# A change to a kernel

A Trainium2 kernel in raw Bass. Each change is traced through the code before it is run; then its result is given, and at the end why.

## The inputs

The reference program's inputs, by name, type and shape:

~~~text
L0_attn_x: float32 [4, 1024, 128]
L0_attn_Wq: float32 [128, 128]
L0_attn_Wk: float32 [128, 128]
L0_attn_Wv: float32 [128, 128]
L0_attn_Wf1: float32 [128, 8]
L0_attn_Wf2: float32 [8, 128]
L0_attn_Wg: float32 [128, 16]
L0_attn_Wo1: float32 [128, 8]
L0_attn_Wo2: float32 [8, 128]
L0_attn_ln_w: float32 [128]
L0_attn_Wout: float32 [128, 128]
L0_ffn_w_router: float32 [16, 128]
L0_ffn_gate_up_proj: float32 [16, 128, 512]
L0_ffn_down_proj: float32 [16, 256, 128]
L0_ffn_w_gate: float32 [256, 128]
L0_ffn_w_up: float32 [256, 128]
L0_ffn_w_down: float32 [128, 256]
~~~

## The kernel

This version passes the check below. Parts that the changes do not touch are left out, as marked.

~~~python
import numpy as np
import concourse.bass as bass
from concourse import mybir
from contextlib import ExitStack
F32 = mybir.dt.float32
I32 = mybir.dt.int32
U32 = mybir.dt.uint32
ALU = mybir.AluOpType
ACT = mybir.ActivationFunctionType
AX = mybir.AxisListType
B, N, D = 4, 1024, 128
H = 16
HD = D // H
C = 32
P = 128
NOUT = (N + 2) // 3
L2 = -(-NOUT // C)
# ... lines 18 to 20 left out
NT = L1 + L2
# ... lines 22 to 24 left out
E, F = 16, 256
COLS = P * HD
HALF = COLS // 2
# ... lines 28 to 77 left out
FF, Y, K, PP, VV = range(5)
HEAD = AT["diag8"][1]
GROUPS = [(L1 - 1, L1)]
GROUPS += [(max(hi - 4, 0), hi) for hi in range(L1 - 1, 0, -4)]
GROUPS += [(max(hi - 4, L1), hi) for hi in range(NT, L1, -4)]
QGROUPS = [(4 * g, min(4 * g + 4, L2)) for g in range(-(-L2 // 4))]
OGROUPS = [(4 * g, 4 * g + 4) for g in range((L2 - 3) // 4)] + [(L2 - 3, L2 - 1), (L2 - 1, L2)]
NG, NQ, NO = len(GROUPS), len(QGROUPS), len(OGROUPS)
def tile_of(step):
    return L1 - 1 - step if step < L1 else L1 + NT - 1 - step
# ... lines 88 to 142 stand in the diff
def ports():
    count, at = [0] * 8, {}
    def put(kind, n, b):
        at[kind, n] = (b, count[b])
        count[b] += 1
    for kind, n, b in FIRST:
        put(kind, n, b)
    first = list(count)
    for k, (kind, n) in enumerate(u for i in range(NT) for u in uses(i)):
# ... lines 152 to 156 left out
def build(nc, a, out, xs, ys, scr):
    ctx = ExitStack()
    with ctx:
        def sb(name, shape, dt=F32):
            return ctx.enter_context(nc.sbuf_tensor(name, shape, dt))
        def sem(name):
            return ctx.enter_context(nc.semaphore(name))
        V, S, G, T = nc.vector, nc.scalar, nc.gpsimd, nc.tensor
# ... lines 165 to 186 left out
        rks = early[:, late0 + OTHERS.n * D:late0 + OTHERS.n * D + HALF]
# ... lines 188 to 196 left out
        ch_o = early[:, 0:HD * C * 4].rearrange("p (i c v) -> p i c v", i=HD, c=C)
        PIECE = HALF // (HD * HD)
        ENDS = (0, C // 2, C - 4, C)
        PIECE_AT = max(i for i in range(NT) for kind, n in uses(i) if kind == "rk") + 2
# ... lines 201 to 225 left out
        rk = sb("rk", [P, NT * H])
# ... lines 227 to 238 left out
                                               sem("s_rows_zeroed"))
        s_filled = [sem(f"s_filled{b}") for b in range(8)]
        s_taken = [sem(f"s_taken{b}") for b in range(8)]
# ... lines 242 to 256 stand in the diff
        s_var, s_sd2, s_rs2, s_at, s_x1 = sem("s_var"), sem("s_std2"), sem("s_rstd2"), sem("s_at"), sem("s_x1")
        gu = steps[:].rearrange("p a b c -> p (a b c)")[:, 0:E * 2 * F]
        dw = steps[:].rearrange("p a b c -> p (a b c)")[:, E * 2 * F:E * 3 * F]
# ... lines 260 to 272 left out
        late = [early[:, ch_end + j * D:ch_end + (j + 1) * D] for j in range(OTHERS.n)]
        for t in (MIXED, OTHERS):
            q = {}
            fb[t.name] = q
            if t is OTHERS:
# ... lines 278 to 280 left out
                q["rows"] = late
                q["shared"] = late
# ... lines 283 to 302 left out
            for name in ("mx", "mw", "slot"):
# ... lines 304 to 314 left out
        ch_t = [r.rearrange("p (c i j) -> p c i j", c=PIECE, i=HD) for r in (rks, wnat_all[:, 0:HALF])]
# ... lines 316 to 327 left out
        left = steps[:].rearrange("p a b c -> p (a b c)")[:, E * 3 * F:L1 * 5 * P]
# ... lines 329 to 336 left out
        e_sg = rk[:].rearrange("p (u d) -> p u d", u=U)
        e_h, e_hT = sb("e_h", [P, U, F]), sb("e_hT", [P, U, F])
        xnT = [e_h[:].rearrange("p u f -> p (u f)"), e_hT[:].rearrange("p u f -> p (u f)")]
        yk_at = e_y[:].rearrange("p b u d -> p (b u d)")
# ... lines 341 to 373 left out
        SETS = (OTHERS, MIXED)
        AHEAD = 14
        VAR_HALF = OGROUPS[1][1]
# ... lines 377 to 383 stand in the diff
        block = ctx.enter_context(nc.Block())
        ORDER = [s for lo, hi in GROUPS for s in range(lo, hi)]
        LN_BATCH = [5, 21]
        def ln_batch(n):
            at = ORDER.index(GROUPS[n][0])
# ... lines 389 to 391 left out
        def wide_of(n):
            lo, hi = GROUPS[n]
            return (hi - lo) * P
        def tiles3(ap, n):
            return ap[:, 0:wide_of(n)].rearrange("p (s x) -> p s x", x=P)
        def taken(kind, n):
            b, k = PORT[kind, n]
            return s_taken[b], k + 1
        def slot(lo, hi, k):
            return steps[:, lo:hi, k, :]
        def cols(ap, lo, hi):
# ... lines 403 to 425 left out
        def pairs_in_out(engine, run):
# ... lines 427 to 434 left out
            def pair(i, k, ahead):
                if ahead > 2:
# ... lines 437 to 444 left out
        def _(sp):
# ... lines 446 to 449 left out
            first, third = GROUPS[1][0], GROUPS[2][0]
# ... lines 451 to 481 left out
            for m, (lo, hi) in enumerate(GROUPS):
                if m < EARLY:
                    sp.wait_ge(s_xn, sum(hi - lo for lo, hi in GROUPS[:m + 1]))
                else:
                    sp.wait_ge(s_xna, sum(hi - lo for lo, hi in GROUPS[EARLY:m + 1]))
# ... lines 487 to 494 left out
            sp.wait_ge(s_xst, 16 * B * NG)
# ... lines 496 to 519 left out
            for r in (0, 1):
# ... lines 521 to 532 left out
                sp.dma_start(scr["m"][r].rearrange("(b p) x -> p b x", p=P),
                             state[:].rearrange("p a (b x) -> p (a b) x", b=B // 2)).then_inc(s_mout, 16)
                sp.wait_ge(s_mout, 16 * (r + 1))
# ... lines 536 to 544 left out
                sp.dma_start(scr["b"][r].rearrange("(b p) x -> p b x", p=P),
                             sums if r else b_out.rearrange("p (b x) -> p b x", b=B)).then_inc(s_bout, 16)
                sp.wait_ge(s_bout, 16 * (r + 1))
# ... lines 548 to 606 left out
        def _(act):
# ... lines 608 to 621 left out
            def row_std(b):
                q = fb[MIXED.name]
                lo, hi, sums = b_out_of(b)
                act.wait_ge(s_fmv, hi)
                S.activation(q["rstd"][:, lo:hi], q["mv"][:, lo:hi, 1], ACT.Sqrt, bias=eps[:]).then_inc(s_fsd, 1)
# ... lines 627 to 636 left out
            def norm(n):
                lo, hi = GROUPS[n]
                act.wait_ge(s_lns, ln_batch(n))
                for s in range(lo, hi):
                    at = ORDER.index(s)
                    S.activation(xr[s], xr[s], ACT.Identity, bias=shift[:, at:at + 1],
                                 scale=rstd[:, at:at + 1]).then_inc(s_xna, 1)
            def evict(kind, n, dst, func=ACT.Copy, cols=HALF, rows=P):
                b, k = PORT[kind, n]
                act.wait_ge(s_filled[b], k + 1)
                src = bank[b][0:rows, 0:cols]
                S.activation(dst, src, func).then_inc(s_taken[b], 1)
            def evict_slot(kind, n, k, func):
                lo, hi = GROUPS[n]
                b, at = PORT[kind, n]
                act.wait_ge(s_filled[b], at + 1)
                S.activation(slot(lo, hi, k), tiles3(bank[b], n), func).then_inc(s_taken[b], 1)
            def k_square(n):
                lo, hi = GROUPS[n]
                act.wait_ge(*taken("K", n))
                S.activation(slot(lo, hi, PP), slot(lo, hi, K), ACT.Square).then_inc(s_sq, 1)
            def k_norm(n):
                lo, hi = GROUPS[n]
                evict("squares", n, rk[:, lo * H:hi * H], ACT.Sqrt, (hi - lo) * H)
            def spread_rk(n):
                lo, hi = GROUPS[n]
                act.wait_ge(s_rk, n + 1)
# ... lines 664 to 669 stand in the diff
            def front(i):
                for kind, n in uses(i):
                    if kind == "xT":
                        evict(kind, n, xnT[n % 2][:, 0:wide_of(n)], cols=wide_of(n))
                    if kind == "K":
                        evict_slot(kind, n, K, ACT.Silu)
# ... lines 676 to 678 left out
                    if kind == "Q":
                        lo, hi = GROUPS[n]
                        evict(kind, n, qT[:, (lo - L1) * P:(hi - L1) * P], ACT.Silu, wide_of(n))
                    if kind == "G":
                        evict_slot(kind, n, Y, ACT.Sigmoid)
                    if kind == "F":
# ... lines 685 to 690 stand in the diff
                        evict(kind, n, wT_rest, cols=2 * P + E)
                    if kind == "xaT":
                        lo, hi = QGROUPS[n]
                        evict(kind, n, gateT[:, lo * P:hi * P], cols=(hi - lo) * P)
                    if kind == "gate":
                        lo, hi = QGROUPS[n]
                        evict(kind, n, gateT[:, lo * P:hi * P], ACT.Sigmoid, (hi - lo) * P)
                    if kind == "rowsT":
                        lo, hi = OTHERS.groups[n]
                        evict(kind, n, xT_route(n), cols=(hi - lo) * P)
                    if kind == "logits":
                        lo, hi = OTHERS.groups[n]
                        evict(kind, n, fb[OTHERS.name]["lg"][:, lo * E:hi * E], cols=(hi - lo) * E)
                    if kind == "ranks":
                        evict(kind, n, fb[OTHERS.name]["lg"], cols=OTHERS.n * E)
                    if kind == "woT":
                        evict(kind, n, woutT, cols=P)
                        act.wait_ge(s_wl, 32)
                        S.activation(wide_out[:, 0:D], wout[:], ACT.Copy, scale=lnw[:]).then_inc(s_wx, 1)
                    if kind == "woR":
# ... lines 711 to 713 left out
                    if kind == "woC":
                        evict(kind, n, wide_out[:], cols=D + E)
                    if kind == "xmT":
                        lo, hi = QGROUPS[n]
                        evict(kind, n, wnat_all[:, 0:(hi - lo) * P], cols=(hi - lo) * P)
                    if kind == "xmL":
                        lo, hi = QGROUPS[n]
                        evict(kind, n, lg_x[:, lo * E:hi * E], cols=(hi - lo) * E)
                    if kind == "totals":
# ... lines 723 to 737 left out
            evict("xT", 0, xnT[0][:, 0:wide_of(0)], cols=wide_of(0))
            evict_slot("K", 0, K, ACT.Silu)
            k_square(0)
            evict("low", 0, wlowT[:].rearrange("p a b -> p (a b)"), cols=2 * P, rows=HD)
            evict("xT", 1, xnT[1][:, 0:wide_of(1)], cols=wide_of(1))
            evict_slot("K", 1, K, ACT.Silu)
            k_square(1)
            S.activation(warm[:, 3:4], eps[:], ACT.Sqrt)
            evict("wfo", 0, wfo[:].rearrange("p a b -> p (a b)"), cols=2 * P)
# ... lines 747 to 749 left out
            evict_slot("G", 0, Y, ACT.Sigmoid)
            spread_rk(0)
            evict_slot("F", 0, FF, ACT.Sigmoid)
            spread_rk(1)
            evict_slot("G", 1, Y, ACT.Sigmoid)
            evict_slot("F", 1, FF, ACT.Sigmoid)
            evict_slot("V", 0, VV, ACT.Silu)
            evict_slot("V", 1, VV, ACT.Silu)
            evict("xT", 2, xnT[0][:, 0:wide_of(2)], cols=wide_of(2))
            def scaled_rows(t, lo, hi):
# ... lines 760 to 762 left out
                for j in range(lo, min(hi, t.n)):
                    if t is OTHERS and j == 4 * HALF // D:
                        act.wait_ge(s_mout, 32)
                    S.activation(q["scaled"][j], q["shared"][j], ACT.Copy, scale=q["score"][:, j:j + 1]).then_inc(s_sc, 1)
            def states_out(k):
                lo, hi = ENDS[k:k + 2]
                act.wait_ge(s_ca, C + 1 + hi)
                S.activation(ch_o[:, :, lo:hi, :], ch_s[:, lo:hi].rearrange("p c v i -> p i c v"), ACT.Copy).then_inc(s_co, 1)
# ... lines 771 to 806 left out
                    if dst is ucopy:
                        act.wait_ge(s_bp[h], NT + 1)
                S.activation(dst, ps[2][:], ACT.Copy).then_inc(s_bc, 1)
# ... lines 810 to 815 stand in the diff
                             ).then_inc(s_cp, 1)
            for i in range(NT):
                for kind, n in uses(i):
                    if kind == "rk":
# ... lines 820 to 838 left out
            def silu(run, i, k, u, b):
# ... lines 840 to 842 left out
                S.activation(e_sg[:, u], b_gu(run, b)[u][:, 0:F], ACT.Silu).then_inc(s_es, 1)
# ... lines 844 to 850 left out
            def pairs(run):
                def pair(i, k, ahead):
                    if ahead:
                        silu(run, i, k + 1, 0, (k + 1) % 2)
                    copy_h(run, i, k)
                    if ahead:
                        silu(run, i, k + 1, 1, (k + 1) % 2)
                    if ahead > 1:
# ... lines 859 to 914 left out
                act.wait_ge(s_var, part + 1)
                S.activation(rstd2[:, lo:hi], b_var[:, lo:hi], ACT.Sqrt, bias=eps[:]).then_inc(s_sd2, 1)
# ... lines 917 to 926 stand in the diff
            shared_rows(MIXED, 0)
            row_std(2)
            mixed_rows(2)
            row_std(3)
            shared(MIXED)
            pairs(RUNS[2])
        def pool_tt(dst, src, tile, k, h, w):
            tile = tile if type(tile) is int else G.snap(tile)
            return G.tensor_tensor(wide(dst, w), wide(src, w), per_col(tile, k, 1, h, w), ALU.mult)
        @block.gpsimd
        def _(pool):
            G.memset(zeros[:], 0.0).then_inc(s_zero, 1)
            G.memset(eps[:], LN_EPS).then_inc(s_zero, 1)
            G.memset(xf[:], 0.0).then_inc(s_xfz, 1)
            G.memset(no_row[:, 0:D], 0.0).then_inc(s_none, 1)
            G.memset(no_row[:, D:], float(B * N)).then_inc(s_none, 1)
            pool.wait_ge(s_wa, 80)
            G.tensor_copy(wge[:].rearrange("p (h i) -> p h i", i=HD),
                          wgs[:].unsqueeze(2).to_broadcast([P, H, HD])).then_inc(s_wge, 1)
            def scatter_tile(t, j):
                q, m = fb[t.name], t is MIXED
                pool.wait_ge(s_sc, TB[t.name] + j + 1 + m)
                G.indirect_dma_start(slots if m else xs[t.name],
                                     bass.IndirectOffsetOnAxis(ap=q["idx"][:, j:j + 1].bitcast(U32), axis=0),
                                     q["sent" if m else "scaled"][j], None).then_inc(s_scat[t.name], 16)
            def gather(t, lo, hi, part):
# ... lines 953 to 955 left out
                for j in range(lo, hi):
                    pool.wait_ge(s_o, next(g + 1 for g, (_, end) in enumerate(OGROUPS) if back_at + (j + 1) * D <= end * COLS))
# ... lines 958 to 966 stand in the diff
                lo, hi = GROUPS[n]
                pool.wait_ge(s_gk, n + 1)
                pool.wait_ge(*taken("F", n))
                G.tensor_tensor(slot(lo, hi, Y), slot(lo, hi, PP), slot(lo, hi, FF), ALU.mult).then_inc(s_y, 1)
            def y_keys(n):
                lo, hi = GROUPS[n]
                pool.wait_ge(s_y, n + 1)
                if n:
                    b, k = PORT["c", n - 1]
                    pool.wait_ge(s_filled[b], k + 1)
                G.tensor_tensor(tiles3(yk_at, n), slot(lo, hi, Y), slot(lo, hi, K), ALU.mult).then_inc(s_yk, 1)
# ... lines 978 to 983 stand in the diff
            y_keys(0)
            gate_keys(1)
            p_of(0)
            y_of(1)
            y_keys(1)
            for h in (0, 1):
                pool.sem_inc(s_bp[h], 1)
            def v_times_u(h, step):
                if step in NEED:
                    pool.wait_ge(*taken("V", NEED.index(step)))
                pool.wait_ge(s_uc[h], step + 2)
                pool.wait_ge(s_ba[h], step + 1)
                pool_tt(vterm[:, h], ucopy[:, h], tile_of(step), VV, h, HD).then_inc(s_bp[h], 1)
            def add_u_term(h, step):
# ... lines 998 to 1008 stand in the diff
                    y_of(coming)
                for h in (1, 0):
# ... lines 1011 to 1016 stand in the diff
            first = NT + 2
            SCATTER_AT = [j + 2 if j < 4 else SHARED_EVERY * (j // 4) + j % 4 + 1 for j in range(OTHERS.n)]
            def starts_out(k):
                cols = slice(4 * ENDS[k], 4 * ENDS[k + 1])
                if k < 2:
                    pool.wait_ge(s_co, k + 1)
# ... lines 1023 to 1032 stand in the diff
                            scr["s"].rearrange("(g q) x -> q g x", q=P)[:, :, cols]).then_inc(s_chout, 16)
            pool.wait_ge(s_xz, 48)
            pool.wait_ge(s_idx, 1)
            for m in range(1, 2 * C):
# ... lines 1037 to 1040 left out
                G.tensor_copy(ch_pr[:, m % 2, :, :, HD], ch_b[r][:, :, i, :]).then_inc(s_cb, 1)
                if m in SCATTER_AT:
                    scatter_tile(OTHERS, SCATTER_AT.index(m))
                if m == C + ENDS[1] + 5:
                    starts_out(0)
                if m == C + ENDS[1] + 9:
                    starts_in(0, 1)
# ... lines 1048 to 1054 stand in the diff
            for i in range(L2):
                tile = i + L1
                for h in (0, 1):
                    pool.wait_ge(s_state[h], i + (first + 1))
                    pool_tt(decayed[:, h], state[:, h], tile, FF, h, 4).then_inc(s_dec[h], 1)
                for h in (0, 1):
                    pool.wait_ge(s_state[h], i + (first + 2))
                    G.tensor_tensor(qs[:, i, h],
                                    state[:, h].rearrange("p (x v) -> p x v", v=4),
                                    qT[:, i * P:(i + 1) * P].unsqueeze(2).to_broadcast([P, P, 4]),
                                    ALU.mult).then_inc(s_q[h], 1)
            gather(OTHERS, 0, AHEAD, 0)
            q, run = fb[MIXED.name], RUNS[2]
            def tokens(k):
                b = k % DEEP
                pool.wait_ge(s_row[b], 16 * (k // DEEP + 1))
                G.tensor_copy(e_to[:, k], e_row[:, b, :, D]).then_inc(s_to, 1)
# ... lines 1072 to 1080 left out
            for k in range(run.n):
# ... lines 1082 to 1085 left out
                for u in range(U):
                    G.indirect_dma_start(out_rows, bass.IndirectOffsetOnAxis(ap=e_to[:, k, u:u + 1].bitcast(U32), axis=0),
# ... lines 1088 to 1090 left out
        def _(dve):
# ... lines 1092 to 1110 left out
            def row_scales(b):
# ... lines 1112 to 1116 left out
                V.scalar_tensor_tensor(shift_mixed[:, lo:hi], q["mv"][:, lo:hi, 0], -1.0, q["rstd"][:, lo:hi], ALU.mult,
                                       ALU.mult).then_inc(s_fsh, 1)
# ... lines 1119 to 1123 left out
            def route_part(part):
# ... lines 1125 to 1133 left out
                if part == 0:
                    dve.wait_ge(s_cst2, 16)
                    for g in range(NOG):
                        dve.wait_ge(*taken("logits", g))
# ... lines 1138 to 1141 left out
                if part == 1:
# ... lines 1143 to 1146 left out
                    later(V.tensor_tensor(oh, oh, prefer, ALU.mult))
# ... lines 1148 to 1150 left out
                if part == 3:
# ... lines 1152 to 1154 left out
                    V.tensor_tensor(oh, oh, c["valid_" + t.name].unsqueeze(2).to_broadcast(full), ALU.mult
                                    ).then_inc(s_oh, 1)
                if part == 4:
                    dve.wait_ge(*taken("totals", 0))
# ... lines 1159 to 1179 left out
                if part == 8:
                    settle()
                    dve.wait_ge(*taken("ranks", 0))
# ... lines 1183 to 1189 left out
                if part == 9:
                    settle()
                    later(V.tensor_reduce(q["slot"], ne(r_a), AX.X, ALU.add))
                    settle()
                    V.tensor_tensor(q["idx"][:], q["slot"], c["spare_" + t.name], ALU.add).then_inc(s_idx, 1)
            def te_of(q):
                return q["r_te"][0:1].rearrange("p (m e) -> p m e", e=E)
            def route(t):
# ... lines 1198 to 1204 left out
                ranks, totals = b_rank[t.name]
# ... lines 1206 to 1210 left out
                link(V.tensor_tensor(oh, oh, prefer, ALU.mult))
                link(V.tensor_reduce(q["mw"], oh, AX.X, ALU.max))
                link(V.tensor_tensor(oh, prefer, q["mw"].unsqueeze(2).to_broadcast(full), ALU.is_equal))
                V.tensor_tensor(oh, oh, c["valid_" + t.name].unsqueeze(2).to_broadcast(full), ALU.mult).then_inc(s_oh, 1)
# ... lines 1215 to 1219 left out
                if m:
                    row_scales(NW - 1)
                    V.tensor_tensor(mx_mixed[:], q["mx"], q["rstd"][:], ALU.mult).then_inc(s_mxs, 1)
# ... lines 1223 to 1225 left out
                link(V.tensor_copy(en(r_tot), totals[:, 0:w].rearrange("p (n e) -> p e n", e=E)))
                link(V.tensor_tensor_scan(r_inc, r_keep, r_tot, 0.0, ALU.mult, ALU.add))
# ... lines 1228 to 1230 left out
                link(V.tensor_tensor_scan(r_ti, r_one, r_nt, 0.0, ALU.mult, ALU.add))
                link(V.tensor_tensor(r_ts, r_ti, r_nt, ALU.subtract))
                link(V.tensor_tensor(r_inc, r_inc, r_tot, ALU.subtract))
                link(V.scalar_tensor_tensor(en(r_inc), r_ts.unsqueeze(2).to_broadcast([P, E, t.n]), float(P), en(r_inc),
                                            ALU.mult, ALU.add))
                link(V.tensor_tensor(ne(r_a), ranks[:, 0:w].rearrange("p (n e) -> p n e", e=E),
                                     en(r_inc).rearrange("p e n -> p n e"), ALU.add))
                link(V.tensor_tensor(ne(r_a), ne(r_a), oh, ALU.mult))
                link(V.tensor_reduce(q["slot"], ne(r_a), AX.X, ALU.add))
                V.tensor_tensor(q["idx"][:], q["slot"], c["spare_" + t.name], ALU.add).then_inc(s_idx, 1)
# ... lines 1241 to 1249 left out
            def shared_h(t, g, k):
# ... lines 1251 to 1255 left out
                V.tensor_tensor(f_h[t.name][:, k, 0:w], f_silu[t.name][:, 0:w], b_up[k][:, 0:w], ALU.mult).then_inc(s_fh, 1)
# ... lines 1257 to 1262 left out
            def gate(run, i, k, b):
                if type(i) is not int or i + k + run.g0:
                    dve.wait_ge(s_eht, i + (k + run.g0))
                for u in range(U):
                    dve.wait_ge(s_es, i * U + ((k + run.g0) * U + u + 1))
                    V.tensor_tensor(e_h[:, u], e_sg[:, u], b_gu(run, b)[u][:, F:], ALU.mult).then_inc(s_eh, 1)
# ... lines 1269 to 1279 left out
            def ln_shift(batch):
                lo, hi = ([0] + LN_BATCH + [NT])[batch:batch + 2]
                V.scalar_tensor_tensor(shift[:, lo:hi], mv[:, lo:hi, 0], -1.0, rstd[:, lo:hi], ALU.mult, ALU.mult
                                       ).then_inc(s_lns, 1)
            def norm(n):
                for s in range(*GROUPS[n]):
                    at = ORDER.index(s)
                    V.tensor_scalar(xr[s], xr[s], mv[:, at, 0:1], rstd[:, at:at + 1], ALU.subtract,
                                    ALU.mult).then_inc(s_xn, 1)
            def rk_of(n):
                lo, hi = GROUPS[n]
                ap = rk[:, lo * H:hi * H]
                dve.wait_ge(*taken("squares", n))
# ... lines 1293 to 1295 left out
            def keys(n):
                lo, hi = GROUPS[n]
                b, k = PORT["rk", n]
                dve.wait_ge(s_filled[b], k + 1)
                V.tensor_tensor(slot(lo, hi, K), slot(lo, hi, K), tiles3(bank[b], n), ALU.mult).then_inc(s_taken[b], 1)
            def c_keys(n):
                lo, hi = GROUPS[n]
                b, k = PORT["c", n]
                dve.wait_ge(s_filled[b], k + 1)
                V.tensor_tensor(slot(lo, hi, PP), slot(lo, hi, PP), tiles3(bank[b], n), ALU.mult).then_inc(s_taken[b], 1)
            def front(i):
# ... lines 1307 to 1315 stand in the diff
                if i == 2:
                    ln_scale(2)
                    ln_shift(2)
# ... lines 1319 to 1332 left out
            ln_stats(LN_BATCH[0], ORDER.index(GROUPS[3][0]))
# ... lines 1334 to 1338 left out
            ln_stats(ORDER.index(GROUPS[3][0]), LN_BATCH[1])
# ... lines 1340 to 1342 left out
            keys(0)
            norm(2)
            ln_shift(1)
            def products(h, tile, ready, w):
                dve.wait_ge(s_state[h], ready)
                st = state[:, h].unsqueeze(1).to_broadcast([P, 2, HALF]).rearrange("p e (x w) -> p e x w", w=w)
                V.tensor_tensor(work[:, h].rearrange("p e (x w) -> p e x w", w=w), st, per_col(tile, Y, 2, h, w),
                                ALU.mult).then_inc(s_prod[h], 1)
            def grow(h, tile, ready):
                dve.wait_ge(s_state[h], ready)
                st = bank[2 * h].unsqueeze(1).to_broadcast([P, 3, HALF]).rearrange("p e (x w) -> p e x w", w=HD)
                V.tensor_tensor(grown[:, :, h].rearrange("p e (x w) -> p e x w", w=HD), st, per_col(tile, FF, 3, h, HD),
                                ALU.mult).then_inc(s_prod[h], 1)
            def update(h, tile, done, w, used=None):
                terms = ps[h][:].rearrange("p e (x w) -> p e x w", w=w)
                dve.wait_ge(s_red[h], done)
                V.tensor_tensor(terms, terms, per_col(tile, K, 2, h, w), ALU.mult).then_inc(s_term[h], 1)
# ... lines 1360 to 1366 left out
            def u_term(h, i):
                dve.wait_ge(s_usum[h], i + 1)
                if i in NEED:
                    dve.wait_ge(s_p, NEED.index(i) + 1)
                V.tensor_tensor(wide(work[:, h, 1], HD), wide(ps[h][:, 1], HD), per_col(tile_of(i), PP, 1, h, HD),
                                ALU.mult).then_inc(s_uterm[h], 1)
            def y_term(h, i):
                dve.wait_ge(s_red[h], i + 1)
                V.tensor_tensor(wide(bank[2 * h], HD), wide(bank[2 * h], HD), per_col(tile_of(i), K, 1, h, HD),
                                ALU.mult).then_inc(s_term[h], 1)
# ... lines 1377 to 1380 left out
            def move_on(h, i):
                if i == NT:
                    dve.wait_ge(s_mout, 16)
# ... lines 1384 to 1390 left out
            def step(h, i):
                if i in NEED:
                    dve.wait_ge(s_yk, NEED.index(i) + 1)
                grow(h, tile_of(i), i + 1 + (i >= L1))
            step(1, 0)
            keys(1)
            c_keys(0)
# ... lines 1398 to 1400 left out
            for i in range(1, NT + 1):
                u_term(1, i - 1)
                y_term(1, i - 1)
                if i == 1:
                    c_keys(1)
# ... lines 1406 to 1417 left out
            def beside(m):
# ... lines 1419 to 1424 left out
                elif (m - PAIRS_FROM) % PAIR_EVERY == 0 and 0 <= (m - PAIRS_FROM) // PAIR_EVERY < BESIDE:
                    k = (m - PAIRS_FROM) // PAIR_EVERY
                    gate(RUNS[0], 0, k, k % 2)
# ... lines 1428 to 1430 left out
            for r, n in ((0, C), (1, C - 1)):
# ... lines 1432 to 1434 left out
                for i in range(n):
# ... lines 1436 to 1438 left out
                    V.tensor_tensor(ch_pr[:, m % 2, :, :, 0:HD],
                                    ch_t[(m - 1) // PIECE % 2][:, i % PIECE].unsqueeze(1).to_broadcast([P, 4, HD, HD]),
                                    ch_s[:, i].unsqueeze(2).to_broadcast([P, 4, HD, HD]), ALU.mult).then_inc(s_cm, 1)
# ... lines 1442 to 1444 left out
                    beside(m - BEGIN)
            dve.wait_ge(s_ca, 2 * C + 1)
# ... lines 1447 to 1453 stand in the diff
            products(0, L1, r0, 4)
            products(1, L1, r0, 4)
            update(0, L1, NT + 1, 4)
            def gated(g):
                lo, hi = OGROUPS[g]
                dve.wait_ge(s_o, g + 1)
                V.tensor_tensor(cols(og[g], 0, hi - lo), psum(4 + g, lo, hi), cols(gateT, lo, hi), ALU.mult).then_inc(s_og, 1)
# ... lines 1461 to 1464 left out
            def step(i, ends, first_gated=False):
                products(0, i + L1, i + r0, 4)
                update(1, i + (L1 - 1), i + NT, 4, i)
                if ends:
                    gate(RUNS[1], i, -1, 0)
# ... lines 1470 to 1485 left out
            def added(lo, hi, sums, at):
                for j in range(lo, hi):
                    row = xf[:, MIXED.rows[j]]
                    V.scalar_tensor_tensor(row, sums[:, j - at, 0:D], rstd2[:, j:j + 1], row, ALU.mult, ALU.add
                                           ).then_inc(s_x1, 1)
            def rows_of_bank(b):
                lo, hi, sums = b_out_of(b)
                dve.wait_ge(s_at, b + 1)
                V.tensor_tensor(lg_mixed.rearrange("p (n e) -> p n e", e=E)[:, lo:hi], sums[:, :, D:],
                                rstd2[:, lo:hi].unsqueeze(2).to_broadcast([P, hi - lo, E]), ALU.mult).then_inc(s_lgs, 1)
# ... lines 1496 to 1523 left out
            gate(RUNS[2], 0, 0, 0)
# ... lines 1525 to 1533 left out
            def pair(i, k, ahead):
                if ahead:
                    gate(RUNS[2], i, k + 1, (k + 1) % 2)
# ... lines 1537 to 1542 left out
        def _(pe):
# ... lines 1544 to 1550 left out
            def x_transposes_of(n):
                lo, hi = GROUPS[n]
                if n < EARLY:
                    pe.wait_ge(s_xn, sum(hi - lo for lo, hi in GROUPS[:n + 1]))
                else:
                    pe.wait_ge(s_xna, sum(hi - lo for lo, hi in GROUPS[EARLY:n + 1]))
# ... lines 1557 to 1560 left out
            def project(kind, n):
# ... lines 1562 to 1566 left out
                if kind == "F" and n == 0:
                    pe.wait_ge(*taken("wfo", 0))
                pe.wait_ge(*taken("xT", n))
# ... lines 1570 to 1605 left out
            def gates(g):
                lo, hi = QGROUPS[g]
                pe.wait_ge(*taken("xaT", g))
# ... lines 1609 to 1617 left out
            def row_logits(g):
                lo, hi = OTHERS.groups[g]
                if g == 0:
                    pe.wait_ge(*taken("ffn_w", 1))
                pe.wait_ge(*taken("rowsT", g))
# ... lines 1623 to 1630 left out
            def out_router(n):
                pe.wait_ge(*taken("woT", n))
                filled("woR", n, T.matmul(port("woR", n)[:, 0:E], woutT, wrT, start=True, stop=True))
            def out_centred(n):
                pe.wait_ge(s_cst2, 16)
                pe.wait_ge(s_wx, 1)
                pe.wait_ge(*taken("woR", n))
# ... lines 1638 to 1645 left out
            def mixed_logits(g):
                lo, hi = QGROUPS[g]
                pe.wait_ge(*taken("xmT", g))
# ... lines 1649 to 1692 left out
            def rank(t):
                pe.wait_ge(s_oh, 2)
                ranks, totals = b_rank[t.name]
                T.matmul(ranks[:, 0:t.n * E], c["before"], fb[t.name]["oh"], start=True, stop=True)
                T.matmul(totals[:, 0:t.n * E], c["ones"], fb[t.name]["oh"], start=True, stop=True).then_inc(s_rank, 1)
# ... lines 1698 to 1708 left out
            pe.wait_ge(*taken("low", 0))
# ... lines 1710 to 1811 left out
            def gate_up(run, i, k, b, u):
                ex = pe.snap(then[u], min_val=0, max_val=E - 1)
                pe.wait_ge(s_ex, i + (k + run.g0 + 1))
                T.matmul(b_gu(run, b)[u], e_xT[:, b, u], gu[:, bass.ds(ex * (2 * F), 2 * F)],
# ... lines 1816 to 1823 left out
            def down(run, i, k, of):
# ... lines 1825 to 1827 left out
                for u in range(U):
                    for f in (0, 1):
                        ins = T.matmul(b_y(run, k % 2)[:, u * D:(u + 1) * D], e_hT[:, u, f * P:(f + 1) * P],
                                       dw[:, bass.ds(ex[u] * F + f * D, D)], start=(f == 0), stop=(f == 1))
                ins.then_inc(s_ey, 1)
            def pairs(run):
                def loaded(i, k):
                    return i * 8 + 16 * (k // 2 + 1 + run.base[k % 2])
                def pair(i, k, ahead):
                    if ahead:
# ... lines 1838 to 1840 left out
                    if ahead:
                        gate_up(run, i, k + 1, (k + 1) % 2, 1)
                    if ahead > 1:
                        x_transposes(run, i, k + 2, k % 2, loaded(i, k + 2))
                    down(run, i, k, now if ahead else then)
# ... lines 1846 to 1860 left out
            def forward(i, h):
                pe.wait_ge(s_prod[h], i + (NT + 1))
                T.matmul(bank[2 * h + 1], c["block"], work[:, h, 1], start=True, stop=True)
                T.matmul(bank[2 * h], c["minus"], work[:, h, 0], start=True, stop=False)
                pe.wait_ge(s_vd[h], i + 1)
                T.matmul(bank[2 * h], c["block"], vterm[:, h], start=False, stop=True).then_inc(s_red[h], 1)
            def step(i, begins, ends):
                forward(i, 0)
# ... lines 1869 to 1872 left out
                forward(i, 1)
# ... lines 1874 to 1885 left out
            def output(g):
                lo, hi = OGROUPS[g]
                for h in (0, 1):
                    pe.wait_ge(s_q[h], hi + 1)
                for odd in (0, 1):
                    heads = c["pair"][:, (1 - odd) * H:(3 - odd) * H]
                    for m in range(HD // 2):
                        v = 2 * m + odd
                        ins = T.matmul(bank[4 + g][m * 2 * H:(m + 1) * 2 * H, 0:(hi - lo) * P], heads,
                                       qs[:, lo:hi, v // 4, :, v % 4], start=not odd, stop=bool(odd),
                                       tile_position=(0, m * 2 * H))
                ins.then_inc(s_o, 1)
            def centred(g):
                lo, hi = OGROUPS[g]
                pe.wait_ge(s_og, g + 1)
                T.matmul(bank[4 + g][:, 0:(hi - lo) * P], c["centre"], og[g], start=True, stop=True).then_inc(s_centred, 1)
# ... lines 1902 to 1913 left out
                            ins = T.matmul(b_var[:, s:s + 1], osq[:, s * P:(s + 1) * P], c["share"], start=True, stop=True)
                ins.then_inc(s_var, 1)
            assert run.n + 1 <= L2 - 2 and NO == NW == 4
# ... lines 1917 to 1929 stand in the diff
            pe.wait_ge(s_state[0], NT + 3 + L2)
            variances(0, VAR_HALF)
            output(2)
            output(3)
            out_of(1)
            centred(2)
            centred(3)
# ... lines 1937 to 1969 left out
~~~

## The check

Each version is built for the chip and then run in the instruction-level simulator with its race detector on. The run must end, and the outputs must be finite and agree with the reference within bounds. A version can fail by a data race, a semaphore race, a deadlock, NaN or inf, wrong values, a read of memory that it has not written, or a refusal by the build. The simulator fills memory that was never written with NaN and refuses most reads of bytes that still belong to an earlier tile.

## Change 1, to the kernel above

~~~diff
--- before.py
+++ after.py
@@ -88,55 +88,60 @@
 NEED = [next(i for i in range(NT) if tile_of(i) == hi - 1) for lo, hi in GROUPS]
 EARLY = 3
 NORMED = {i: EARLY + i for i in range(NG - EARLY)}
+ROWS_T = [9, 11, 13, 15, 17, 19]
+LOGITS = [10, 13, 14, 17, 18, 20]
 def uses(i):
-    found, late = [], []
+    quick, slow, late = [], [], []
     if i == 0:
-        found += [("K", 2), ("V", 2)]
+        slow += [("K", 2), ("V", 2)]
     if i == 1:
-        found += [("G", 2), ("F", 2)]
+        slow += [("G", 2), ("F", 2)]
     for n in range(EARLY, NG):
         ahead = NEED[n] - i
         if ahead == 8:
-            found.append(("xT", n))
+            quick.append(("xT", n))
         if ahead == 7:
-            found += [("K", n), ("V", n)]
             if GROUPS[n][0] >= L1:
-                found.append(("Q", n))
+                slow.append(("Q", n))
+            slow += [("K", n), ("V", n)]
         if ahead == 6:
-            found += [("G", n), ("F", n)]
-    for n in range(2, NG):
-        ahead = NEED[n] - i
+            slow.append(("squares", n))
         if ahead == 5:
-            found.append(("squares", n))
-        if ahead == 4:
-            late.append(("rk", n))
+            quick.append(("rk", n))
+            slow += [("G", n), ("F", n)]
         if ahead == 2:
-            late.append(("c", n))
+            quick.append(("c", n))
+    if i == NEED[2] - 5:
+        slow.append(("squares", 2))
+    if i == NEED[2] - 4:
+        late.append(("rk", 2))
+    if i == NEED[2] - 2:
+        late.append(("c", 2))
     if i in (2, 3):
-        found.append(("ffn_w", i - 2))
+        quick.append(("ffn_w", i - 2))
     for g in range(NQ):
         if i == 8 + 4 * g:
-            found.append(("xaT", g))
-        if i == 11 + 4 * g:
-            found.append(("gate", g))
+            quick.append(("xaT", g))
+        if i == 9 + 4 * g:
+            slow.append(("gate", g))
     for g in range(len(OTHERS.groups)):
-        if i == 9 + 2 * g:
-            found.append(("rowsT", g))
-        if i == 10 + 2 * g:
-            found.append(("logits", g))
+        if i == ROWS_T[g]:
+            quick.append(("rowsT", g))
+        if i == LOGITS[g]:
+            quick.append(("logits", g))
     if i == 25:
-        found += [("ranks", 0), ("totals", 0)]
+        quick += [("ranks", 0), ("totals", 0)]
     if i == 26:
-        found.append(("woT", 0))
+        quick.append(("woT", 0))
     if i == 27:
-        found.append(("woR", 0))
+        quick.append(("woR", 0))
     if i == 29:
-        found.append(("woC", 0))
+        quick.append(("woC", 0))
     if 28 <= i < 28 + NQ:
-        found.append(("xmL", i - 28))
+        quick.append(("xmL", i - 28))
     if 27 <= i < 27 + NQ:
-        found.append(("xmT", i - 27))
-    return found + late
+        quick.append(("xmT", i - 27))
+    return quick + slow + late
 FIRST = [("xT", 0, 0), ("K", 0, 2), ("low", 0, 7), ("xT", 1, 1), ("K", 1, 3), ("wfo", 0, 7), ("squares", 0, 6),
          ("squares", 1, 7), ("G", 0, 4), ("F", 0, 5), ("rk", 0, 6), ("G", 1, 1), ("rk", 1, 7), ("F", 1, 3), ("V", 0, 4),
          ("c", 0, 6), ("V", 1, 5), ("xT", 2, 7), ("c", 1, 4)]
@@ -242,15 +247,16 @@
         s_wge = sem("s_wge")
         s_sq, s_nm, s_rk, s_rke = sem("s_ksq"), sem("s_normmax"), sem("s_rk"), sem("s_rk_spread")
         s_gk, s_y, s_yk, s_p = sem("s_gk"), sem("s_y"), sem("s_yk"), sem("s_p")
+        s_key, s_ck = sem("s_keys"), sem("s_c_keys")
         two = lambda n: [sem(f"{n}{h}") for h in (0, 1)]
         s_state, s_prod, s_red, s_term = two("s_state"), two("s_prod"), two("s_red"), two("s_term")
         s_add, s_dec, s_uc, s_bp, s_ba = two("s_add"), two("s_dec"), two("s_uc"), two("s_bp"), two("s_ba")
         s_usum, s_uterm = two("s_usum"), two("s_uterm")
         s_bc = sem("s_bcopy")
         s_min, s_bin = sem("s_matrices_in"), sem("s_sums_in")
-        s_mout, s_bout, s_sout = sem("s_m_out"), sem("s_b_out"), sem("s_s_out")
+        s_mout, s_bout = sem("s_m_out"), sem("s_b_out")
         s_cm, s_cb, s_ca = sem("s_chain_mul"), sem("s_chain_sums"), sem("s_chain_state")
-        s_chout = sem("s_chain_out")
+        s_chout, s_part = sem("s_chain_out"), [sem(f"s_s_out{k}") for k in range(3)]
         s_cp, s_co, s_ce = sem("s_chain_pieces"), sem("s_chain_copied"), sem("s_chain_end_copied")
         s_vd, s_q = two("s_vd"), two("s_q")
         s_o, s_og, s_centred, s_osq = sem("s_o"), sem("s_og"), sem("s_centred"), sem("s_osq")
@@ -377,7 +383,7 @@
         TB = {OTHERS.name: 0, MIXED.name: OTHERS.n}
         GA = {OTHERS.name: 0, MIXED.name: len(OTHERS.groups)}
         both = OTHERS.tiles // U
-        BESIDE = 11
+        BESIDE = 12
         RUNS = [Run(OTHERS, 0, BESIDE, 0, (0, 0)),
                 Run(OTHERS, BESIDE, both - BESIDE, BESIDE, ((BESIDE + 1) // 2, BESIDE // 2)),
                 Run(MIXED, 0, MIXED.tiles // U, both, ((BESIDE + 1) // 2 + both - BESIDE, BESIDE // 2))]
@@ -664,6 +670,8 @@
                 if n:
                     b, k = PORT["rk", n - 1]
                     act.wait_ge(s_filled[b], k + 1)
+                if n > EARLY:
+                    act.wait_ge(s_key, n - EARLY)
                 S.activation(rks[:, 0:wide_of(n)].rearrange("p (s i) -> p s i", i=HD),
                              rk[:, lo * H:hi * H].unsqueeze(2).to_broadcast([P, (hi - lo) * H, HD]),
                              ACT.Copy).then_inc(s_rke, 1)
@@ -685,6 +693,10 @@
                         evict_slot(kind, n, FF, ACT.Sigmoid)
                     if kind == "squares":
                         k_norm(n)
+                    if kind == "rk" and n >= EARLY:
+                        evict(kind, n, rks[:, 0:wide_of(n)], cols=wide_of(n))
+                    if kind == "c" and n >= EARLY:
+                        evict(kind, n, yk_at[:, 0:wide_of(n)], cols=wide_of(n))
                     if kind == "ffn_w" and n == 0:
                         evict(kind, n, wT[:, 0:4].rearrange("p k x -> p (k x)"))
                     if kind == "ffn_w" and n == 1:
@@ -810,6 +822,8 @@
             def piece(q):
                 r, at = q // 4, q % 4 * PIECE
                 act.wait_ge(s_min, 32 * (r + 1))
+                if q == 0:
+                    act.wait_ge(s_key, NG - EARLY)
                 if q > 1:
                     act.wait_ge(s_cm, PIECE * (q - 1))
                 S.activation(ch_t[q % 2], ch_m[r][:, :, at:at + PIECE, :].rearrange("p j c i -> p c i j"), ACT.Copy
@@ -917,10 +931,10 @@
             squares_of(0)
             squares_of(1)
             token_std(0, 0, VAR_HALF)
+            row_std(0)
             squares_of(2)
             squares_of(3)
             token_std(1, VAR_HALF, L2)
-            row_std(0)
             mixed_rows(0)
             row_std(1)
             mixed_rows(1)
@@ -958,9 +972,19 @@
                     G.indirect_dma_start(q["back"][:, j * D:(j + 1) * D], None, ys[t.name],
                                          bass.IndirectOffsetOnAxis(ap=q["idx"][:, j:j + 1].bitcast(U32), axis=0)
                                          ).then_inc(s_gat[part], 16)
+            def keys(n):
+                lo, hi = GROUPS[n]
+                pool.wait_ge(*taken("rk", n))
+                G.tensor_tensor(slot(lo, hi, K), slot(lo, hi, K), tiles3(rks, n), ALU.mult).then_inc(s_key, 1)
+            def c_keys(n):
+                lo, hi = GROUPS[n]
+                pool.wait_ge(*taken("c", n))
+                G.tensor_tensor(slot(lo, hi, PP), slot(lo, hi, PP), tiles3(yk_at, n), ALU.mult).then_inc(s_ck, 1)
             def gate_keys(n):
                 lo, hi = GROUPS[n]
                 pool.wait_ge(*taken("rk", n))
+                if n >= EARLY:
+                    pool.wait_ge(s_key, n - EARLY + 1)
                 pool.wait_ge(*taken("G", n))
                 G.tensor_tensor(slot(lo, hi, PP), slot(lo, hi, Y), slot(lo, hi, K), ALU.mult).then_inc(s_gk, 1)
             def y_of(n):
@@ -978,6 +1002,8 @@
             def p_of(n):
                 lo, hi = GROUPS[n]
                 pool.wait_ge(*taken("c", n))
+                if n >= EARLY:
+                    pool.wait_ge(s_ck, n - EARLY + 1)
                 G.tensor_tensor(slot(lo, hi, PP), slot(lo, hi, PP), slot(lo, hi, Y), ALU.subtract).then_inc(s_p, 1)
             gate_keys(0)
             y_of(0)
@@ -998,11 +1024,11 @@
                 pool.wait_ge(s_uterm[h], step + 1)
                 G.tensor_tensor(decayed[:, h], decayed[:, h], work[:, h, 1], ALU.add).then_inc(s_add[h], 1)
             for i in range(1, NT + 1):
-                coming = NEED.index(i + 2) if i + 2 in NEED[2:] else None
+                coming = 2 if i + 2 == NEED[2] else None
                 add_u_term(1, i - 1)
                 if coming is not None:
                     gate_keys(coming)
-                if i in NEED[1:]:
+                if i in NEED[1:EARLY]:
                     p_of(NEED.index(i))
                 add_u_term(0, i - 1)
                 if coming is not None:
@@ -1011,6 +1037,16 @@
                     v_times_u(h, i - 1)
                 if coming is not None:
                     y_keys(coming)
+                for n in range(EARLY, NG):
+                    if NEED[n] - i == 4:
+                        keys(n)
+                        gate_keys(n)
+                    if NEED[n] - i == 3:
+                        y_of(n)
+                        y_keys(n)
+                    if NEED[n] - i == 1:
+                        c_keys(n)
+                        p_of(n)
                 if i in (2, 3, 4):
                     G.memset(xa_all if i == 2 else early[:, late0 + (i - 3) * OTHERS.n * D // 2:
                                                          late0 + (i - 2) * OTHERS.n * D // 2], 0.0).then_inc(s_rowz, 1)
@@ -1023,10 +1059,11 @@
                 else:
                     pool.wait_ge(s_ce, 1)
                 G.dma_start(scr["s"].rearrange("(l i) x -> l i x", i=HD)[:, :, cols],
-                            ch_o[:, :, ENDS[k]:ENDS[k + 1], :].rearrange("l i c v -> l i (c v)")).then_inc(s_sout, 16)
+                            ch_o[:, :, ENDS[k]:ENDS[k + 1], :].rearrange("l i c v -> l i (c v)")).then_inc(s_part[k], 16)
             def starts_in(lo, hi):
                 cols = slice(4 * ENDS[lo], 4 * ENDS[hi])
-                pool.wait_ge(s_sout, 16 * hi)
+                for k in range(lo, hi):
+                    pool.wait_ge(s_part[k], 16)
                 pool.wait_ge(s_mout, 32)
                 pool.wait_ge(s_scat[OTHERS.name], 16 * OTHERS.n)
                 G.dma_start(state[:].rearrange("p v (b x) -> p (v b) x", b=B)[:, :, cols],
@@ -1048,7 +1085,8 @@
                 if m == C + ENDS[2] + 2:
                     starts_out(1)
             starts_out(2)
-            starts_in(1, 3)
+            starts_in(1, 2)
+            starts_in(2, 3)
             pool.wait_ge(s_scat[OTHERS.name], 16 * OTHERS.n)
             for h in (0, 1):
                 pool.sem_inc(s_q[h], 1)
@@ -1307,9 +1345,9 @@
                 for kind, n in uses(i - 1):
                     if kind == "squares":
                         rk_of(n)
-                    if kind == "rk":
+                    if kind == "rk" and n < EARLY:
                         keys(n)
-                    if kind == "c":
+                    if kind == "c" and n < EARLY:
                         c_keys(n)
                 if i == 1:
                     centre_router()
@@ -1447,7 +1485,7 @@
             V.tensor_copy(ch_o[:, :, ENDS[2]:, :], ch_s[:, ENDS[2]:C].rearrange("p c v i -> p i c v")).then_inc(s_ce, 1)
             for k in range((2 * C - 1 - BEGIN - PAIRS_FROM) // PAIR_EVERY + 1, BESIDE):
                 gate(RUNS[0], 0, k, k % 2)
-            dve.wait_ge(s_chout, 32)
+            dve.wait_ge(s_chout, 48)
             for h in (0, 1):
                 dve.sem_inc(s_state[h], 1)
             r0 = NT + 3
@@ -1917,13 +1955,15 @@
             for i in range(run.n + 1, L2 - 2):
                 for h in (0, 1):
                     forward(i, h)
-            for i in (L2 - 2, L2 - 1):
-                output(i - L2 + 2)
-                for h in (0, 1):
-                    forward(i, h)
+            output(0)
+            for h in (0, 1):
+                forward(L2 - 2, h)
+            output(1)
+            forward(L2 - 1, 0)
+            centred(0)
+            forward(L2 - 1, 1)
             pe.wait_ge(s_eo, run.g0 + run.n + 1)
             pe.wait_ge(s_bc, 2)
-            centred(0)
             centred(1)
             pe.wait_ge(*taken("woC", 0))
             out_of(0)
~~~

### Trace

1. Hunks in order.
   - `uses(i)`: new schedule and order (quick, slow, late), plus `ROWS_T` and `LOGITS`. It feeds `PORT`, `s_filled`, `s_taken` and `PIECE_AT`.
   - Semaphores: `s_key`, `s_ck` and `s_part[0..2]` are new; `s_sout` goes.
   - `BESIDE` 11 to 12, `RUNS` bases.
   - `spread_rk`: a wait on `s_key`.
   - Scalar `front`: `rk` evicted to `rks`, `c` to `yk_at`, for n >= 3.
   - `piece(0)`: a wait on `s_key`.
   - `row_std(0)` moves earlier.
   - Pool: `keys`, `c_keys`, waits in `gate_keys` and `p_of`, new trip positions.
   - `starts_out`/`starts_in`: `s_part`, and a third inbound DMA.
   - DVE: `keys`/`c_keys` only for n < 3; `s_chout` 48.
   - PE: `centred(0)` goes between the last two forwards.

2. Numbers. L2 = ceil(342/32) = 11. The line for L1 is left out. `e_sg` is `rk[P, NT*H]` split into U parts, and `S.activation(e_sg[:, u], b_gu(run, b)[u][:, 0:F]` needs 256 columns per part. `xnT` from `[P, U, F]` holds 512 columns, so U = 2 fits, giving NT*16 = 512, NT = 32, L1 = 21. GROUPS are (20,21), (16,20), (12,16), (8,12), (4,8), (0,4), (28,32), (24,28), (21,24), so NG = 9. NEED = 0, 1, 5, 9, 13, 17, 21, 25, 29. From n = 1 the spacing is 4. With L1 = 22 two groups would be one step apart, which would matter in step 5, but 33*16/2 = 264 does not match F.

3. Schedule for n = 3 (NEED 9): xT at 1, K and V at 2, squares at 3, rk, G and F at 4, c at 7. Pool: `keys` and `gate_keys` at 5, `y_of` and `y_keys` at 6, `c_keys` and `p_of` at 8. For n = 8 (29): xT 21, Q, K, V 22, squares 23, rk 24, c 27; pool 25, 26, 28. For n = 2: K, V and squares at 0, with squares after K in `slow`; G and F at 1 before rk in `late`; c at 3. Its pool work stays at 3 and `p_of(2)` at 5. `s_gk`, `s_y`, `s_yk` and `s_p` still count in group order.

4. Is `rks` overwritten while in use? `spread_rk(n)` writes it, the rk matmul reads it, and `evict("rk")` waits `s_filled[b] >= k+1` before writing, so that matmul has ended. Pool `keys(n)` waits `taken("rk", n)`, then increments `s_key`. `spread_rk(4)` waits `s_key >= 1`, which is keys(3). `spread_rk(3)` needs only rk(2) filled, since group 2 is still taken from PSUM by DVE. Last, `piece(0)` waits `s_key >= 6`, and keys(3..8) are six increments. `PIECE_AT` becomes 24+2 = 26, after pool trip 25. No cycle shows: scalar trip 24 evicts rk(8) before it gets there.

5. Is `yk_at` overwritten while in use? `y_keys(n)` waits only `s_filled` of c(n-1), not the eviction that now writes the same buffer. Taken alone this would let `y_keys(4)` race with evict c(3). Pool order decides it: `c_keys(3)` at trip 8 waits `taken("c", 3)` and signals `s_ck`, and `p_of(3)` waits `s_ck >= 1`. `y_keys(4)` comes at trip 10. For n = 5 and c(4): `c_keys` at 12, `y_keys` at 14. For n = 8 and c(7): 24, then 26. `y_keys(3)` follows c(2), which has no eviction. The spacing of 4 closes this.

6. Pool after pool. The Trainium skill (GPSIMD reference) says consecutive Pool instructions are no barrier between Q7 cores. `gate_keys` waits `s_key`, `y_of` waits `s_gk`, `y_keys` waits `s_y`, and `p_of` waits `s_ck`. Each product read has its completion wait. All new operands (`rks`, `yk_at`, `steps`) are SBUF, and at most 512 columns are used in a HALF = 512 buffer, so GpSimd touches no PSUM.

7. Do the DVE readers see finished K and PP? `step` waits `s_yk >= NEED.index(i)+1`; `y_keys` follows the waited `s_key` and `taken("F")`. `u_term` waits `s_p`, behind `s_ck`. Both hold. `keys` writing K after the Square read it is ordered through `s_sq`, the squares matmul and the rk chain.

8. Can scalar block on c? `front(7)` waits c(3) filled; PE needs `y_keys(3)` from pool trip 6. That trip waits for u copies of step 5 and F from trip 4, both earlier than trip 7. The distance is one trip looser than before. `spread_rk(3)` at 4 needs `rk_of(3)` in DVE trip 4 from squares at 3, the old spacing of one.

9. Other uses. At i = 13 the list gives logits(1) before rowsT(2), and at 17 logits(3) before rowsT(4), so even one route buffer would be safe. `gate` one trip after `xaT` waits `taken("xaT", g)`. Last logits stay at 20. The bank rule in `ports` is left out; consumers walk the same list as PE.

10. Chain transfers. `s_part[k]` carries one DMA each and waits 16. Before, a later DMA's partial increments could fill a shared count; now they cannot. `s_chout` gets three increments of 16, and DVE waits 48, the full sum. ENDS = (0,16,28,32) give disjoint columns 0:64, 64:112, 112:128.

11. `BESIDE` = 12: run 0 ends with k = 11, six pairs on each buffer; bases (6, 6) for run 1 and (6 + both - 12, 6) for run 2 match run 1 using buffer 0 only. DVE's tail loop runs to BESIDE. The scalar, PE and load tails of run 0 are left out, so a parity assumption there cannot be read.

12. PE tail. `centred(0)` writes bank 4, which `output(0)` already wrote before the `s_eo` and `s_bc` waits, so those waits did not guard the bank. It waits `s_og >= 1`, after DVE read bank 4. Cycle? It sits after `forward(10, 0)` and before `forward(10, 1)`. DVE must reach `gated(0)` without needing the latter's result; `first_gated` in `step` suggests it lies inside a step, ahead of the trailing update of half 1, but that line is left out.

13. `row_std(0)` before `squares_of(2)`: it needs `s_fmv` for bank 0, hence `out_of(0)` and the first `rstd2` half. PE reaches `out_of(0)` and `variances(0, VAR_HALF)` before `centred(2)`, and `token_std(0, 0, VAR_HALF)` precedes it on scalar. The DVE order of the two halves is left out; the printed lines show no cycle.

14. Weighing. No fault is found. The riskiest new access is the eviction of c into `yk_at` against the next `y_keys`, closed by `pool.wait_ge(*taken("c", n))` in `c_keys`, which the pool meets two trips earlier. What remains open is a deadlock from step 12 or 13, or the run 0 handover. The forecast is a pass.

Verdict before the run: it passes the check (chance of passing: 73 in 100).

### Result

The version passed the check. It also gave the right result on a Trainium2 chip.

## Why change 1 passed

A near version failed with a semaphore race:

~~~text
SemaphoreRace: Pool (I-2282) waits for semaphore $177 s_s_out >= 32, which can be met by Pool (I-2274) (incremented it to 32) and also by Pool (I-2279) (incremented it to 48): on hardware the wait may pass after either.
~~~

From that version to this one:

~~~diff
--- before.py
+++ after.py
@@ -255,7 +255,7 @@
         s_bc = sem("s_bcopy")
         s_min, s_bin = sem("s_matrices_in"), sem("s_sums_in")
-        s_mout, s_bout, s_sout = sem("s_m_out"), sem("s_b_out"), sem("s_s_out")
+        s_mout, s_bout = sem("s_m_out"), sem("s_b_out")
         s_cm, s_cb, s_ca = sem("s_chain_mul"), sem("s_chain_sums"), sem("s_chain_state")
-        s_chout = sem("s_chain_out")
+        s_chout, s_part = sem("s_chain_out"), [sem(f"s_s_out{k}") for k in range(3)]
         s_cp, s_co, s_ce = sem("s_chain_pieces"), sem("s_chain_copied"), sem("s_chain_end_copied")
         s_vd, s_q = two("s_vd"), two("s_q")
@@ -1060,8 +1060,9 @@
                     pool.wait_ge(s_ce, 1)
                 G.dma_start(scr["s"].rearrange("(l i) x -> l i x", i=HD)[:, :, cols],
-                            ch_o[:, :, ENDS[k]:ENDS[k + 1], :].rearrange("l i c v -> l i (c v)")).then_inc(s_sout, 16)
+                            ch_o[:, :, ENDS[k]:ENDS[k + 1], :].rearrange("l i c v -> l i (c v)")).then_inc(s_part[k], 16)
             def starts_in(lo, hi):
                 cols = slice(4 * ENDS[lo], 4 * ENDS[hi])
-                pool.wait_ge(s_sout, 16 * hi)
+                for k in range(lo, hi):
+                    pool.wait_ge(s_part[k], 16)
                 pool.wait_ge(s_mout, 32)
                 pool.wait_ge(s_scat[OTHERS.name], 16 * OTHERS.n)
~~~

The easiest place to break was the split of the last inbound transfer. `starts_out(2)` is issued first, then `starts_in(1, 2)` and `starts_in(2, 3)`.

The near version had the old wait `pool.wait_ge(s_sout, 16 * hi)`. For `starts_in(1, 2)` that is 32, while three outbound DMAs add 16 each to the one semaphore. The message shows it: `s_s_out >= 32` can be met by the increment to 32 and also by the one to 48. The third DMA is already issued, so the count does not say that part 1 has landed in `scr["s"]`.

The pre-change kernel was protected. `starts_in(0, 1)` waited for 16 before `starts_out(1)` was issued (m = 57 against m = 62), and `starts_in(1, 3)` waited for 48, the whole total.

Now `.then_inc(s_part[k], 16)` gives each DMA its own semaphore, and `pool.wait_ge(s_part[k], 16)` can be met only by that DMA.

The message supplies the checker's rule. The Trainium skill's DMA page gives the chip's: increments of two DMAs in flight on one semaphore mix, so each needs its own where a wait counts only some of them.

On the other side, `dve.wait_ge(s_chout, 48)` waits for the full sum of the three inbound transfers. The evictions into `rks` and `yk_at` are held by `s_key` and by `taken("c", n)` in `c_keys`.

The trace in hindsight. The forecast was right. Step 10 reached the place that decides the case, though step 14 ranked the `yk_at` eviction as riskiest.

Step 10 is false in "Before, a later DMA's partial increments could fill a shared count". In the kernel before the change the wait for 16 had one DMA issued and the wait for 48 needed all three. The fault arises only when `starts_in(1, 2)` waits for 32 on the shared semaphore after `starts_out(2)`.

Step 2 inferred L1 = 21 and U = 2 from printed shapes, because the lines that set them are left out; the trips in steps 3, 4, 5 and 8 rest on that. Steps 12 and 13 left the DVE order open, and step 11 the tails of run 0. The passing run settles these for the check: no deadlock and right values. The chip run also gave right values.

To carry over. When a wait for the sum of several DMAs on one semaphore is split into waits for single parts, check whether a later DMA on that semaphore is already issued at each wait without being ordered after the increments that the wait counts; if so, give the parts their own semaphores, or issue the later DMA only after that wait.
